# A change to a kernel

A Trainium2 kernel in raw Bass. Each change is traced through the code before it is run; then its result is given, and at the end why.

## The inputs

From the reference program:

~~~python
kernel_name = 'mk_metaformer_d2_conv_nchw128_13fca7'
~~~

The reference program's inputs, by name, type and shape:

~~~text
x: float32 [4, 128, 64, 64]
L0_conv_w_reduce: float32 [32, 128]
L0_conv_b_reduce: float32 [32]
L0_conv_w_span: float32 [392, 32]
L0_conv_b_span: float32 [392]
L0_ffn_sigma: float32 [16]
L0_ffn_phi: float32 [4096, 16]
L0_ffn_M_u: float32 [4, 3, 128, 128]
L0_ffn_M_phi_plus: float32 [4, 16, 128, 128]
L0_ffn_M_phi_minus: float32 [4, 16, 128, 128]
L0_ffn_log_weights: float32 [4]
L0_ffn_gumbel: float32 [4]
L1_conv_W_sp: float32 [16, 9]
L1_conv_b_sp: float32 [9]
L1_conv_W_o1: float32 [128, 8]
L1_conv_b_o1: float32 [8]
L1_conv_W_o2: float32 [8, 128]
L1_conv_b_o2: float32 [128]
L1_conv_W_i1: float32 [128, 8]
L1_conv_b_i1: float32 [8]
L1_conv_W_i2: float32 [8, 128]
L1_conv_b_i2: float32 [128]
L1_ffn_router_w: float32 [128, 8]
L1_ffn_router_b: float32 [8]
L1_ffn_expert_w: float32 [8, 128, 128]
L1_ffn_expert_b: float32 [8, 128]
~~~

## The kernel

This version passes the check below. Parts that the changes do not touch are left out, as marked.

~~~python
from contextlib import ExitStack
import numpy as np
import concourse.bass as bass
from concourse import mybir
F32 = mybir.dt.float32
BF16 = mybir.dt.bfloat16
ALU = mybir.AluOpType
ACT = mybir.ActivationFunctionType
AX = mybir.AxisListType
NB, C, H, W = 4, 128, 64, 64
T = H * W
P = 128
CH = 512
NCH = T // CH
NT = CH // P
# ... lines 16 to 18 left out
PADH, HW = PADW // 2, W // 2
HP = HW + 2 * PADH
NE = 8
KF = 16
KX = KF + 2
NF1, NF2, NA = 17, 128, 16
FT = 64
EPS_C, EPS_T = 1e-6, 1e-5
class Arena:
# ... lines 28 to 33 left out
    def sb(self, name, shape, dt=F32):
        return self.ctx.enter_context(self.nc.sbuf_tensor(f"{self.tag}_{name}", shape, dt))
    def ps(self, name, shape, dt=F32):
        return self.ctx.enter_context(self.nc.psum_tensor(f"{self.tag}_{name}", shape, dt))
    def sem(self, name):
        return self.ctx.enter_context(self.nc.semaphore(f"{self.tag}_{name}"))
# ... lines 40 to 44 left out
def prepare(nc, I, S):
    with Arena(nc, "prep") as A:
# ... lines 47 to 49 left out
        prio = A.sb("prio", [P, 4])
# ... lines 51 to 121 left out
            def step(ins):
                n[0] += 1
                ins.then_inc(dve_done, 1)
                v.wait_ge(dve_done, n[0])
# ... lines 126 to 167 left out
def normalise_in(nc, I, S, R):
    NQ, D = NB * NCH, 4
    with Arena(nc, "lnc") as A:
        ident = A.sb("ident", [P, P])
        wr = A.sb("wr", [P, P])
        rbias = A.sb("rbias", [P, 1])
        eps = A.sb("eps", [P, 1])
# ... lines 175 to 180 left out
        sd = A.sb("sd", [P, D, NT])
# ... lines 182 to 185 left out
        const_in = A.sem("const_in")
        x_in = [A.sem(f"x_in{k}") for k in range(D)]
        outs = [A.sem(f"outs{k}") for k in range(D)]
# ... lines 189 to 206 left out
        def _(sp):
# ... lines 208 to 210 left out
            for b in range(NB):
                for n in range(NCH):
# ... lines 213 to 215 left out
                    for t in range(NT):
                        r0 = PADH + 4 * n + 2 * (t // 2)
                        dst = S["XN"][r0:r0 + 2, :, t % 2, PADH:PADH + HW, b]
# ... lines 219 to 243 left out
        def _(act):
# ... lines 245 to 251 left out
            with act.Fori(0, NQ // D) as i:
# ... lines 253 to 258 left out
                for k in range(D):
# ... lines 260 to 262 left out
                    for t in range(NT):
                        m = act.activation(xn[:, k, t, :], xt[:, k, t, :], ACT.Identity,
                                           bias=nm[:, k, t:t + 1], scale=rs[:, k, t:t + 1])
# ... lines 266 to 271 left out
        def _(v):
            v.sem_inc(red_ready, 4 * D)
            v.wait_ge(const_in, 48)
            for i in range(NQ // D):
# ... lines 276 to 293 left out
                for k in range(D):
                    b, n = divmod(D * i + k, NCH)
                    v.wait_ge(reduced, D * i + k + 1 + D)
                    for t in range(NT):
                        u, y = divmod(t, 2)
                        dst = R[:, 2 * (n % 4) + u].rearrange("r (d j) (n b y z) -> r d j n b y z", d=2, n=2, b=NB, y=2)
                        v.tensor_scalar(dst[:, :, :, n // 4, b, y], pn[:, k, t * P:t * P + P].rearrange(
                            "r (d z j) -> r d j z", d=2, j=8), rbias[:], None, ALU.add).then_inc(red_ready, 1)
def involution(nc, I, S, R):
    NS, NPH = 8, 16
    ROW = 14
    K1 = ROW * 8
    with Arena(nc, "inv") as A:
        Wz = A.sb("wz", [97, NG, 2 * K1])
        mask = A.sb("mask", [P, 4])
        X = A.sb("x", [K1, 4, 2, 4, NB, C])
# ... lines 310 to 320 left out
        def rows_in(eng, band, s, row, tw):
            slot = ROW * (row % 8)
            src = S["XN"][16 * band + row, :, :, 8 * tw:8 * tw + ROW].rearrange("x y w b c -> w (x y) (b c)")
# ... lines 324 to 421 left out
        def _(v):
            v.wait_ge(w_in, 48)
            v.wait_ge(cleared, 1)
            for half in (0, 64):
                for rep in range(2):
                    dst = Wz[half:half + 33, :, K1 * rep:K1 * rep + K1].rearrange("r g (i j) -> r g i j", j=ROW)
                    v.tensor_copy(dst[:, :, 0:7, 0:7], ws[half:half + 33].rearrange(
                        "r g (i j) -> r g i j", j=7)).then_inc(windows, 1)
            for n in range(NPH):
                v.wait_ge(xo_in[n % 2], 32 * (n // 2) + 32)
                for tw in range(4):
# ... lines 433 to 435 left out
                    for g in range(4):
                        if g:
                            v.wait_ge(chosen, 4 * (4 * n + tw) + g)
                        src = pa[:, k, :, 64 * g:64 * g + 64].rearrange("c b (z x) -> c b z x", z=4)
                        v.scalar_tensor_tensor(o, src, mask[:, g:g + 1], o, ALU.mult, ALU.add).then_inc(chosen, 1)
HH = 8
def forward(nc, I, S):
    NU = NB * 2
    with Arena(nc, "fwd") as A:
        ident = A.sb("ident", [P, P])
        d1 = A.sb("d1", [P, 2 * P])
        eps = A.sb("eps", [P, 1])
# ... lines 448 to 455 left out
        sd = A.sb("sd", [P, 2, 16])
# ... lines 457 to 459 left out
        pf = A.ps("pf", [P, 4, CH])
        const_in, eps_ready = A.sem("const_in"), A.sem("eps_ready")
# ... lines 462 to 485 left out
        def _(v):
# ... lines 487 to 500 left out
            def body(n, k, more, i):
# ... lines 502 to 505 left out
                for c in range(4):
                    v.wait_ge(f_done, 8 * n + 2 * c + 2)
                    v.tensor_copy(so[:, 1, k, 2 * c:2 * c + 2, :].rearrange("p h m -> p (h m)"),
                                  pf[:, 2 * (c % 2) + 1, :]).then_inc(so_ready, 1)
            statistics(0, 0, 0)
            units(body)
            for n in range(2):
                v.wait_ge(f_done, 8 * NU + 2 * n + 2)
                v.tensor_copy(po[:, 1, 8 * n:8 * n + 8, :].rearrange("p h m -> p (h m)"),
                              pf[:, 2 * n + 1, 0:16 * KX]).then_inc(so_ready, 1)
        @block.scalar
        def _(act):
            act.sem_inc(u_ready, 2)
            act.sem_inc(so_ready, 2)
            act.sem_inc(so_a, 2)
            for half in range(2):
                for k in range(2):
                    act.sem_inc(s_out[half][k], 16)
            act.wait_ge(eps_ready, 1)
            def copy(n, k):
                for c in range(4):
                    act.wait_ge(turned, 4 * n + c + 1)
                    act.activation(xt[:, k, 2 * c:2 * c + 2].rearrange("q h p c -> q (h p c)"), pt[:, c],
                                   ACT.Copy).then_inc(xt_ready, 1)
            def normalise(n, k):
                act.wait_ge(mv_ready, n + 1)
                act.activation(sd[:, k], mv[:, k, :, 1], ACT.Sqrt, bias=eps[:]).then_inc(sd_ready, 1)
                act.wait_ge(nm_ready, n + 1)
                for t in range(16):
                    m = act.activation(u[:, k, t // 2, t % 2, :], xt[:, k, t // 2, t % 2, :], ACT.Identity,
                                       bias=nm[:, k, t:t + 1], scale=rs[:, k, t:t + 1])
                m.then_inc(u_ready, 1)
            def body(n, k, more, i):
# ... lines 539 to 542 left out
                for c in range(4):
                    act.wait_ge(f_done, 8 * n + 2 * c + 1)
                    act.activation(so[:, 0, k, 2 * c:2 * c + 2, :].rearrange("p h m -> p (h m)"),
                                   pf[:, 2 * (c % 2), :], ACT.Copy).then_inc(so_a, 1)
                for half, ready in ((0, so_a), (1, so_ready)):
                    act.wait_ge(ready, 4 * n + 6)
                    dst = S["SF"][:, 16 * half:16 * half + 16].rearrange("b f (l y h) m -> b y (f l) (h m)", y=2, l=8)
                    dst = dst[i, k] if isinstance(i, int) else dst[bass.ds(i, 1), k].rearrange("o q m -> (o q) m")
                    act.dma_start(dst, so[:, half, k].rearrange("p h m -> p (h m)")).then_inc(
# ... lines 552 to 555 left out
            for n in range(2):
                act.wait_ge(f_done, 8 * NU + 2 * n + 1)
                act.activation(po[:, 0, 8 * n:8 * n + 8, :].rearrange("p h m -> p (h m)"),
                               pf[:, 2 * n, 0:16 * KX], ACT.Copy).then_inc(so_a, 1)
# ... lines 560 to 568 left out
        def _(pe):
            pe.wait_ge(const_in, 48)
# ... lines 571 to 598 left out
def filters(nc, I, S):
    with Arena(nc, "flt") as A:
        sp_ = A.sb("sp", [P, 2, 2, 2 * KX])
        fw = A.sb("fw", [P, 2, 2, 2, NF2])
# ... lines 603 to 607 left out
        outs = [A.sem(f"outs{k}") for k in range(2)]
        v_done, chain, parts_ready = A.sem("v_done"), A.sem("chain"), A.sem("parts_ready")
# ... lines 610 to 612 left out
        def _(sp):
            for f in range(NF1):
# ... lines 615 to 619 left out
                sp.dma_start(fw[:, k], I["fw"][f].rearrange("b (p s f) -> b p s f", p=2, s=4)[:, :, 0:2]).then_inc(loads[k], 16)
        @block.tensor
        def _(pe):
            for f in range(NF1):
                k = f % 2
                pe.wait_ge(loads[k], 48 * (f // 2) + 48)
                if f >= 2:
                    pe.wait_ge(chain, 4 * (f - 1))
# ... lines 628 to 633 left out
        def _(v):
            n = [0]
            def step(ins):
                n[0] += 1
                ins.then_inc(chain, 1)
                v.wait_ge(chain, n[0])
            for f in range(NF1):
                k = f % 2
                v.wait_ge(v_done, f + 1)
                if f >= 2:
                    v.wait_ge(outs[k], 48 * (f // 2))
                split3(v, pv[:, k], tmp[:], parts[:, k, 0], parts[:, k, 1], parts[:, k, 2], step)
                v.sem_inc(parts_ready, 1)
        @block.scalar
        def _(act):
            for f in range(NF1):
                k = f % 2
                act.wait_ge(parts_ready, f + 1)
                for s in range(3):
                    act.dma_start(S["VS"][s, f].rearrange("k x c f -> k x (c f)"), parts[:, k, s]).then_inc(outs[k], 16)
            for k in range(2):
                act.wait_ge(outs[k], 48 * ((NF1 + 1 - k) // 2))
# ... lines 656 to 658 left out
def spectrum(nc, I, S):
    NTL = NF2 // FT
# ... lines 661 to 663 left out
    with Arena(nc, "spc") as A:
        AS = A.sb("as", [KROWS, 2, C, C], BF16)
        V = A.sb("v", [KROWS, 2, 2, 2, NF2], BF16)
        G = A.sb("g", [P, 2 * FT, C])
        U = A.sb("u", [P, 2, 9, NB, NF2])
        Ss = A.sb("s", [P, 2, 2, NB, 2 * C])
        F = A.sb("f", [P, 2, 2, 4, NF2])
        yo = A.sb("yo", [P, 2, FT // 4, C])
        pz = A.ps("pz", [P, 3, 2, 512])
        pu = A.ps("pu", [P, 2, 512])
        as_in = A.sem("as_in")
        in_v = [A.sem(f"in_v{k}") for k in range(2)]
        in_s = [A.sem(f"in_s{k}") for k in range(2)]
        u_done, u_ready = A.sem("u_done"), A.sem("u_ready")
        g_done, ga, gd = A.sem("g_done"), A.sem("ga"), A.sem("gd")
        y_done, ya, yd = A.sem("y_done"), A.sem("ya"), A.sem("yd")
        y_out = [A.sem(f"y_out{k}") for k in range(2)]
        block = A.ctx.enter_context(nc.Block())
        def y_at(h):
            return pz[:, h // 2, h % 2]
        def one(ap, i):
            if isinstance(i, int):
                return ap[i]
            n = len(ap.shape)
            names = [f"x{k}" for k in range(n)]
            return ap[bass.ds(i, 1)].rearrange(f"{' '.join(names)} -> ({names[0]} {names[1]}) {' '.join(names[2:])}")
        @block.gpsimd
        def _(sp):
            for g, part in enumerate(A_PARTS):
# ... lines 693 to 714 stand in the diff
        @block.tensor
        def _(pe):
            def second_step(f, k, unit):
                b, g = divmod(unit, 3)
                ph = 0 if g == 1 else 1
                fo = 2 if g == 0 else 0
                pe.wait_ge(u_ready, UB * f + unit + 1)
                for part in range(2):
                    m = pe.matmul(pu[:, unit % 2, 0:2 * NF2], Ss[:, k, part, b, ph * C:ph * C + C],
                                  F[:, k, part, fo:fo + 2].rearrange("b s f -> b (s f)"),
                                  start=part == 0, stop=part == 1)
                m.then_inc(u_done, 1)
            def make_g(f, k, t, x, last):
                n = NUN * f + 2 * t + x
                for p in range(NPR):
                    if p >= 3:
                        pe.wait_ge(ga, NPR * n + p - 2)
                        pe.wait_ge(gd, NPR * n + p - 2)
# ... lines 733 to 782 left out
        def _(act):
            act.sem_inc(u_ready, 2)
            act.sem_inc(yd, NH)
            act.sem_inc(y_done, 1)
            act.sem_inc(y_out[0], 64)
            act.sem_inc(y_out[1], 64)
            def u_out(f, k, unit):
                b, g = divmod(unit, 3)
                act.wait_ge(u_done, UB * f + unit + 1)
                src = pu[:, unit % 2, 0:2 * NF2].rearrange("d (s f) -> d s f", s=2)
                act.activation(U[:, k, g, b], src[:, 1], ACT.Copy, scale=-1.0)
                act.activation(U[:, k, 3 + g:9:3, b], src, ACT.Copy).then_inc(u_ready, 1)
            for unit in range(UB):
                u_out(0, 0, unit)
            def body(f, k, last):
                for t in range(NTL):
                    for x in range(2):
                        n = NUN * f + 2 * t + x
                        act.wait_ge(y_done, NH * n + 1)
                        for p in range(NPR):
                            act.wait_ge(g_done, NPR * n + p + 1)
                            act.activation(g_out(p, 0), g_in(p, 0), ACT.Copy).then_inc(ga, 1)
# ... lines 805 to 808 left out
                        if x == 0:
                            act.wait_ge(y_out[t], 64 * f + 64)
                            for h in range(NH):
                                act.wait_ge(y_done, NH * n + h + 2)
                                act.activation(yo[:, t, 4 * h:4 * h + 4, :].rearrange("p g e -> p (g e)"), y_at(h), ACT.Copy).then_inc(ya, 1)
            f_loop(act, body)
        @block.vector
        def _(v):
            def body(f, k, last):
                for t in range(NTL):
                    for x in range(2):
# ... lines 820 to 824 left out
                        if x == 1:
                            for h in range(NH):
# ... lines 827 to 829 left out
                                v.tensor_tensor(y, y_at(h), y, ALU.add).then_inc(yd, 1)
            f_loop(v, body)
        @block.sync
        def _(sp):
            dst = S["YD"].rearrange("f (t g j) r e -> f t j r g e", t=NTL, j=4)
            def body(f, k, last):
                for t in range(NTL):
                    sp.wait_ge(yd, NH * (NTL * f + t + 1) + NH)
                    for j in range(4):
                        sp.dma_start(one(dst[:, t, j], f), yo[32 * j:32 * j + YR, t]).then_inc(y_out[t], 16)
            f_loop(sp, body)
            for t in range(NTL):
                sp.wait_ge(y_out[t], 64 * NF1 + 64)
def inverse(nc, I, S):
    with Arena(nc, "ivs") as A:
# ... lines 845 to 850 left out
        t_done, tr, ti = A.sem("t_done"), A.sem("tr"), A.sem("ti")
# ... lines 852 to 860 left out
        def _(pool):
            def body(f, k, i):
                pool.wait_ge(t_done, 2 * f + 2)
                for part in range(2):
                    src = S["YD"][:, :, 3 * NB * part:3 * NB * part + 2 * NB].rearrange("f p r e -> f p (r e)")
                    pool.dma_start(Y[:, k, part].rearrange("p x m -> p (x m)"), at(src, f)).then_inc(loads[k], 16)
# ... lines 867 to 869 left out
        def _(pe):
            pe.sem_inc(t_done, 4)
# ... lines 872 to 882 left out
        def _(act):
            act.sem_inc(tr, 2)
            act.sem_inc(ti, 2)
            act.sem_inc(t_out[0], 32)
            act.sem_inc(t_out[1], 32)
            def body(f, k, i):
                act.wait_ge(t_out[k], 32 * i + 32)
                act.wait_ge(t_done, 2 * f + 5)
                act.activation(to[:, k, 0, :], pt[:, k, 0, :], ACT.Copy).then_inc(tr, 1)
# ... lines 892 to 908 left out
def tokens_back(nc, I, S, X):
    HB = 32
    D = 4
    with Arena(nc, "bck") as A:
# ... lines 913 to 915 left out
        const_in = A.sem("const_in")
# ... lines 917 to 925 left out
        def _(pool):
            src = S["TD"][0:32].rearrange("f (l h) m -> h (f l) m", l=4)
# ... lines 928 to 932 left out
        def _(pe):
            pe.sem_inc(x_done, D)
            pe.wait_ge(const_in, 32)
# ... lines 936 to 943 left out
        def _(v):
            v.sem_inc(x_added, 2)
            v.wait_ge(const_in, 32)
            with v.Fori(0, HB // D) as i:
                for k in range(D):
# ... lines 949 to 951 left out
                    v.tensor_tensor(xs, px[:, k % 2].rearrange("c (x b) q -> c x b q", x=2), xs, ALU.add).then_inc(x_added, 1)
def ln_tensor(pe, onesm, src, pm, pvar, sq, s, n, credit=0, depth=2):
    for j in range(depth):
        pe.wait_ge(s["src"], depth * n + j + 1 + credit)
        pe.wait_ge(s["d"], depth * n + j + 1)
        pe.matmul(pm[:, j], onesm[:], src(j), start=True, stop=True).then_inc(s["mean"], 1)
    for j in range(depth):
        pe.wait_ge(s["sq"], depth * n + j + 1)
        pe.wait_ge(s["sd"], depth * n + j + 1)
        pe.matmul(pvar[:, j], onesm[:], sq[:, j], start=True, stop=True).then_inc(s["var"], 1)
def ln_vector(v, src, pm, d, sd, out, s, n, depth=2):
    for j in range(depth):
        v.wait_ge(s["mean"], depth * n + j + 1)
        v.wait_ge(s["out"], depth * n + j + 1)
        v.tensor_tensor(d[:, j], src(j), pm[:, j], ALU.subtract).then_inc(s["d"], 1)
    for j in range(depth):
        v.wait_ge(s["rs"], depth * n + j + 1)
        v.tensor_tensor(out(j), d[:, j], sd[:, j], ALU.mult).then_inc(s["out"], 1)
def ln_scalar(act, d, sq, sd, pvar, eps, s, n, depth=2):
    for j in range(depth):
        act.wait_ge(s["d"], depth * n + j + 1 + depth)
        act.wait_ge(s["var"], depth * n + j + 1)
        act.activation(sq[:, j], d[:, j], ACT.Square).then_inc(s["sq"], 1)
    for j in range(depth):
        act.wait_ge(s["var"], depth * n + j + 1 + depth)
        act.wait_ge(s["out"], depth * n + j + 1)
        act.activation(sd[:, j], pvar[:, j], ACT.Ln, bias=eps[:]).then_inc(s["sd"], 1)
    for j in range(depth):
        act.wait_ge(s["sd"], depth * n + j + 1 + depth)
        act.activation(sd[:, j], sd[:, j], ACT.Exp, scale=-0.5).then_inc(s["rs"], 1)
def ln_sems(A, tag):
    return {k: A.sem(f"{tag}_{k}") for k in ("src", "mean", "d", "sq", "var", "sd", "rs", "out")}
def second_norm(nc, I, X, XN, pool4):
    NQ, D = NB * NCH, 4
    with Arena(nc, "ln2") as A:
        onesm = A.sb("onesm", [P, P])
        eps = A.sb("eps", [P, 1])
        d = A.sb("d", [P, D, CH])
        sq = A.sb("sq", [P, D, CH])
        sd = A.sb("sd", [P, D, CH])
        pm = A.ps("pm", [P, D, CH])
        pvar = A.ps("pvar", [P, D, CH])
        s = ln_sems(A, "s")
        set_up, pooled = A.sem("set_up"), A.sem("pooled")
# ... lines 996 to 999 left out
        def _(pool):
            pool.memset(onesm[:], 1.0 / C).then_inc(set_up, 1)
            pool.memset(eps[:], EPS_C).then_inc(set_up, 1)
            pool.sem_inc(s["src"], NQ)
            for name in ("d", "var", "sd", "out"):
                pool.sem_inc(s[name], D)
        @block.tensor
        def _(pe):
            pe.wait_ge(set_up, 2)
# ... lines 1009 to 1011 left out
        def _(act):
            act.wait_ge(set_up, 2)
# ... lines 1014 to 1023 left out
def gates(nc, I, XN, pool4, cosp, ci):
    with Arena(nc, "gat") as A:
# ... lines 1026 to 1035 left out
        ps = A.ps("ps", [P, 512])
        pq = A.ps("pq", [P, 512])
        pr = A.ps("pr", [P, 512])
        w_in, chain, pe_done = A.sem("w_in"), A.sem("chain"), A.sem("pe_done")
        block = A.ctx.enter_context(nc.Block())
        @block.sync
        def _(sp):
            for dst, name in ((wsp, "W_sp"), (bsp, "b_sp"), (wo1, "W_o1"), (bo1, "b_o1"), (wo2, "W_o2"),
                              (wi1, "W_i1"), (bi1, "b_i1"), (wi2, "W_i2"), (bi2, "b_i2")):
                sp.dma_start(dst[:], I[name]).then_inc(w_in, 16)
# ... lines 1046 to 1048 left out
        def _(v):
            n = [0]
            def step(ins):
                n[0] += 1
                ins.then_inc(chain, 1)
                v.wait_ge(chain, n[0])
# ... lines 1055 to 1072 left out
        def _(pe):
            pe.wait_ge(chain, 4)
            pe.wait_ge(w_in, 160)
            for b in range(NB):
                pe.matmul(ps[0:16, b:b + 1], p16[:, b], onek[:], start=True, stop=True)
            pe.matmul(ps[0:8, 8:8 + NB], wo1[:], gap[:], start=True, stop=True)
            pe.matmul(ps[0:8, 16:16 + NB], wi1[:], gap[:], start=True, stop=True).then_inc(pe_done, 1)
            pe.wait_ge(chain, 8)
# ... lines 1081 to 1085 left out
def image(nc, S, XN, ci):
    with Arena(nc, "img") as A:
        vr = A.sb("vr", [1, 4, CH])
        pv = A.ps("pv", [1, 4, CH])
# ... lines 1090 to 1093 left out
        def _(pe):
            for q in range(NB * NCH):
                if q >= 4:
                    pe.wait_ge(vr_ready, q - 3)
                pe.matmul(pv[:, q % 4], ci[:, q // NCH:q // NCH + 1], XN[:, CH * q:CH * q + CH],
                          start=True, stop=True).then_inc(v_done, 1)
        @block.scalar
        def _(act):
            for q in range(NB * NCH):
                act.wait_ge(v_done, q + 1)
                if q >= 4:
                    act.wait_ge(v_out[q % 4], 16 * (q // 4))
                act.activation(vr[:, q % 4], pv[:, q % 4], ACT.Copy).then_inc(vr_ready, 1)
        @block.sync
        def _(sp):
            for q in range(NB * NCH):
                b, n = divmod(q, NCH)
                sp.wait_ge(vr_ready, q + 1)
                sp.dma_start(S["VP"][8 * n + 1:8 * n + 9, b, 1:65],
                             vr[:, q % 4].rearrange("o (h w) -> o h w", w=W)).then_inc(v_out[q % 4], 16)
            for k in range(4):
                sp.wait_ge(v_out[k], 16 * (NB * NCH // 4))
# ... lines 1116 to 1313 stand in the diff
        cosp, ci = A.sb("cosp", [9, NB, C]), A.sb("ci", [P, NB])
        tokens_back(nc, I, S, X)
        with Arena(nc, "l1n") as B:
            XN = B.sb("xn", [P, NB * T])
            pool4 = B.sb("pool4", [P, NB * NCH * 32])
            second_norm(nc, I, X, XN, pool4)
            gates(nc, I, XN, pool4, cosp, ci)
            image(nc, S, XN, ci)
        experts(nc, I, S, X, cosp, out)
def first_mixer(nc, I, S):
    with Arena(nc, "mix") as A:
        R = A.sb("r", [P, 8, 16, P])
        normalise_in(nc, I, S, R)
        involution(nc, I, S, R)
STAGES = (prepare, first_mixer, forward, filters, spectrum, inverse, layer_one)
def tables():
    a, bl = np.arange(NA), np.arange(8)
    d1 = np.zeros((NA, 8, 2, 16, 8))
    th = 2 * np.pi * np.outer(a, np.arange(17)) / 32
    for k in bl:
        d1[:, k, 0, :, k] = np.cos(th[:, 0:16])
        d1[:, k, 1, 0, k] = np.cos(th[:, 16])
        d1[:, k, 1, 1:, k] = -np.sin(th[:, 1:16])
    b, f2 = np.arange(P), np.arange(NF2)
    fw = np.zeros((NF1, P, 2, 4, NF2))
    fi = np.zeros((NF1, NF2, 3, P))
    for f1 in range(NF1):
        f = f1 + 32 * f2
        for z in range(2):
            t = 2 * np.pi * (np.outer(b + z, f) % 4096) / 4096
            c, s = np.cos(t), np.sin(t)
            fw[f1, :, 0, 2 * z:2 * z + 2] = np.stack([c, -s], 1)
            if f1 not in (0, 16):
                fw[f1, :, 1, 2 * z:2 * z + 2] = np.stack([s, c], 1)
        t = 2 * np.pi * (np.outer(f, b) % 4096) / 4096
        w = (1.0 if f1 in (0, 16) else 2.0) / 4096
        fi[f1] = np.stack([np.cos(t), np.sin(t), -np.sin(t)], 1) * w
    d2 = np.zeros((32, 4, NA, 4))
    for k in range(4):
# ... lines 1353 to 1359 stand in the diff
    }
def delta():
    d = np.zeros((T, 2), np.float32)
    d[0:2, 0] = 1.0
    d[2, 1] = 1.0
    return d
def twice(a, at):
    r = np.zeros((len(a), P), np.float32)
    for o in (0, 64):
        r[:, o:o + 32] = a
        r[:, o + 32] = at
    return r
def layout(a):
    g = np.ascontiguousarray
    r = {
        "x": a["x"].reshape(NB, C, T), "w_reduce": twice(a["L0_conv_w_reduce"].T, 0.0), "b_reduce": twice(a["L0_conv_b_reduce"].reshape(1, -1), 1.0).T,
        "w_span": np.concatenate([a["L0_conv_w_span"].T, a["L0_conv_b_span"].reshape(1, -1)]).reshape(33, NG, TAPS),
        "sigma": a["L0_ffn_sigma"], "phix": np.concatenate([a["L0_ffn_phi"], delta()], 1), "Mu": a["L0_ffn_M_u"].transpose(0, 1, 3, 2),
        "Mpp": a["L0_ffn_M_phi_plus"].transpose(0, 1, 3, 2), "Mpm": a["L0_ffn_M_phi_minus"].transpose(0, 1, 3, 2), "lw": a["L0_ffn_log_weights"], "gum": a["L0_ffn_gumbel"],
        "W_sp": a["L1_conv_W_sp"], "b_sp": a["L1_conv_b_sp"].reshape(-1, 1), "W_o1": a["L1_conv_W_o1"],
        "b_o1": a["L1_conv_b_o1"].reshape(-1, 1), "W_o2": a["L1_conv_W_o2"], "b_o2": a["L1_conv_b_o2"],
        "W_i1": a["L1_conv_W_i1"], "b_i1": a["L1_conv_b_i1"].reshape(-1, 1), "W_i2": a["L1_conv_W_i2"],
        "b_i2": a["L1_conv_b_i2"].reshape(-1, 1), "router_w": a["L1_ffn_router_w"], "router_b": a["L1_ffn_router_b"],
        "expert_w": a["L1_ffn_expert_w"].transpose(1, 0, 2).reshape(C, NE * C), "expert_b": a["L1_ffn_expert_b"],
    }
    return {k: g(v) for k, v in r.items()}
def build(nc, I, out, stages):
    def dram(name, shape, dt=F32):
        return nc.dram_tensor(name, shape, dt).ap()
    S = {
# ... lines 1390 to 1393 left out
        "VS": dram("s_vs", [3, NF1, KX, 2, 2, NF2], BF16),
        "YD": dram("s_yd", [NF1, NF2, YR, C]), "TD": dram("s_td", [33, P, 2 * NB * C]),
# ... lines 1396 to 1402 left out
    arrays, I = {}, {}
    for name, a in layout({k: np.asarray(v) for k, v in inputs.items()}).items():
        arrays[f"in_{name}"] = a
        I[name] = nc.dram_tensor(f"in_{name}", a.shape, mybir.dt.from_np(a.dtype), kind="ExternalInput").ap()
# ... lines 1407 to 1409 left out
        I[name] = nc.dram_tensor(f"table_{name}", a.shape, F32, kind="ExternalInput").ap()
# ... lines 1411 to 1414 left out
~~~

## The check

Each version is built for the chip and then run in the instruction-level simulator with its race detector on. The run must end, and the outputs must be finite and agree with the reference within bounds. A version can fail by a data race, a semaphore race, a deadlock, NaN or inf, wrong values, a read of memory that it has not written, or a refusal by the build. The simulator fills memory that was never written with NaN and refuses most reads of bytes that still belong to an earlier tile. The race detector takes semaphore waits and drains, with what follows from them, as order. Queue order serves between TensorE's matmuls and transposes, except in the row-tile case below; on another engine it does not order a compute instruction's write after an earlier compute instruction's read, whatever the distance. It also counts as data races, when nothing orders them, two engines on one PSUM bank and 32-partition quadrant, reads included; two matmuls from different row tiles of one tiling mode into one bank and quadrant; and two Pool instructions in which different Q7 cores both read or both write the same 16 partitions, the cores being counted from each operand's start partition. A wait on an engine's compute instruction covers its earlier compute instructions. Most reads of SBUF or PSUM bytes last written under another tensor's name are refused, padding included.

## Change 1, to the kernel above

~~~diff
--- before.py
+++ after.py
@@ -693,22 +693,25 @@
                 for x in range(2):
                     sp.dma_start(AS[KX * g:KX * g + KX, x].rearrange("k e d -> k (e d)"),
                                  S["AS"][x, part].rearrange("k e d -> k (e d)")).then_inc(as_in, 16)
-            def load(f, k):
+            def load_filters(f, k):
                 for g, part in enumerate(V_PARTS):
                     sp.dma_start(V[KX * g:KX * g + KX, k].rearrange("k x c f -> k (x c f)"),
                                  one(S["VS"][part], f).rearrange("k x c f -> k (x c f)")).then_inc(in_v[k], 16)
+            def load_tokens(f, k):
                 sp.dma_start(F[:, k].rearrange("b p s f -> b (p s f)"), one(I["fw"], f)).then_inc(in_s[k], 16)
                 for part in range(2):
                     src = S["SF"].rearrange("n f b m -> f b n m")
                     sp.dma_start(Ss[:, k, part], one(src, f + 16 * part)).then_inc(in_s[k], 16)
-            load(0, 0)
-            load(1, 1)
+            for k in range(2):
+                load_tokens(k, k)
+                load_filters(k, k)
             with sp.Fori(0, NF1 // 2) as i:
                 for k in range(2):
                     f = 2 * i + k
                     sp.wait_ge(u_done, UB * (f + 1))
+                    load_tokens((f + 2) % NF1, k)
                     sp.wait_ge(g_done, NPR * NUN * (f + 1))
-                    load((f + 2) % NF1, k)
+                    load_filters((f + 2) % NF1, k)
             for k in range(2):
                 sp.wait_ge(in_v[k], 96 * (NF1 // 2 + 1))
                 sp.wait_ge(in_s[k], 48 * (NF1 // 2 + 1))
@@ -1116,198 +1119,267 @@
 def experts(nc, I, S, X, cosp, out):
     GR = 2048
     NGR, GC, GT = NB * T // GR, GR // CH, GR // P
-    NCHAIN = 20
+    NTILE = NGR * GT
     NM = NE - 2
+    LW = GT * NE + GT
     with Arena(nc, "moe") as A:
-        ident, onesm, eps = A.sb("ident", [P, P]), A.sb("onesm", [P, P]), A.sb("eps", [P, 1])
+        ident, cmat, eps = A.sb("ident", [P, P]), A.sb("cmat", [P, P]), A.sb("eps", [P, 1])
+        onec = A.sb("onec", [P, 1])
         ew, rw = A.sb("ew", [P, NE * C]), A.sb("rw", [P, NE])
         rb, prio = A.sb("rb", [P, NE]), A.sb("prio", [P, NE])
         eb = A.sb("eb", [P, GT, C])
-        v9, cs = A.sb("v9", [9, 32, W]), A.sb("cs", [9, C])
-        x3 = A.sb("x3", [P, GC, CH])
-        z = A.sb("z", [P, GC, CH])
-        d, sq, sd = A.sb("d", [P, 2, CH]), A.sb("sq", [P, 2, CH]), A.sb("sd", [P, 2, CH])
-        gb = A.sb("gb", [P, 8, GT, NE])
-        g1 = A.sb("g1", [P, 8, GT])
-        gt = A.sb("gt", [P, P])
+        v9 = A.sb("v9", [9, 2, 32, W])
+        x3 = A.sb("x3", [P, 2, GC, CH])
+        d = A.sb("d", [P, 2, GC, CH])
+        sq = A.sb("sq", [P, GC, CH])
+        gb = A.sb("gb", [P, 2, 9, GT, NE])
+        g1 = A.sb("g1", [P, 9, GT])
+        gt = A.sb("gt", [P, 2, P])
         yt = A.sb("yt", [P, 3, 2, C])
         fin = A.sb("fin", [P, 2, CH])
-        ex = A.ps("ex", [P, 6, CH])
+        ex = A.ps("ex", [P, 4, CH])
+        pd = A.ps("pd", [P, 2, CH])
         pl = A.ps("pl", [P, CH])
         pf = A.ps("pf", [P, CH])
-        pm, pvar = ex[:, 0:2], ex[:, 2:4]
-        const_in, set_up, v9_in = A.sem("const_in"), A.sem("set_up"), A.sem("v9_in")
-        s = ln_sems(A, "s")
-        cs_ready, conv_done, lg_done = A.sem("cs_ready"), A.sem("conv_done"), A.sem("lg_done")
-        arg_ready, exp_ready, gate_ready = A.sem("arg_ready"), A.sem("exp_ready"), A.sem("gate_ready")
-        gt_turned, gt_ready, chain = A.sem("gt_turned"), A.sem("gt_ready"), A.sem("chain")
-        begun = A.sem("begun")
+        const_in, set_up = A.sem("const_in"), A.sem("set_up")
+        v9_in = [A.sem(f"v9_in{k}") for k in range(2)]
+        conv_done, x3_ready, d_done = A.sem("conv_done"), A.sem("x3_ready"), A.sem("d_done")
+        d_ready, sq_ready, lv_done = A.sem("d_ready"), A.sem("sq_ready"), A.sem("lv_done")
+        r_step, arg_ready, exp_ready = A.sem("r_step"), A.sem("arg_ready"), A.sem("exp_ready")
+        gate_ready, gt_turned, gt_ready = A.sem("gate_ready"), A.sem("gt_turned"), A.sem("gt_ready")
+        chain, ex_done, begun = A.sem("chain"), A.sem("ex_done"), A.sem("begun")
         mixed, yt_used, fin_ready = A.sem("mixed"), A.sem("yt_used"), A.sem("fin_ready")
         outs = [A.sem(f"outs{k}") for k in range(2)]
         block = A.ctx.enter_context(nc.Block())
+        def logits(i):
+            return pl[:, LW * (i % 2):LW * (i % 2) + GT * NE]
+        def variance(i):
+            return pl[:, LW * (i % 2) + GT * NE:LW * (i % 2) + LW]
+        gt_at = pl[:, 2 * LW:2 * LW + P]
         @block.sync
         def _(sp):
-            for dst, src in ((ident[:], I["ident"]), (ew[:], I["expert_w"]), (rw[:], I["router_w"]),
+            for dst, src in ((ident[:], I["ident"]), (cmat[:], I["cmat"]), (ew[:], I["expert_w"]), (rw[:], I["router_w"]),
                              (rb[:], I["router_b"].partition_broadcast(P)), (prio[:], I["prio8"])):
                 sp.dma_start(dst, src).then_inc(const_in, 16)
             sp.wait_ge(set_up, 3)
             for t in range(GT):
                 sp.dma_start(eb[NE * t:NE * t + NE, t, :], I["expert_b"]).then_inc(const_in, 16)
-            dst = out.rearrange("b c (h n m) -> b h n c m", h=2, n=GC)
-            with sp.Fori(0, NGR) as i:
-                for n in range(GC):
-                    sp.wait_ge(fin_ready, GC * i + n + 3)
-                    sp.dma_start(dst[bass.ds(i // 2, 1), bass.ds(i % 2, 1), n].rearrange(
-                        "o a c m -> (o a c) m"), fin[:, n % 2]).then_inc(outs[n % 2], 16)
+            dst = out.rearrange("b c (n m) -> b n c m", m=CH)
+            for c in range(NGR * GC):
+                sp.wait_ge(fin_ready, 2 * c + 2)
+                sp.dma_start(dst[c // NCH, c % NCH], fin[:, c % 2]).then_inc(outs[c % 2], 16)
             for k in range(2):
-                sp.wait_ge(outs[k], 16 * NGR * GC // 2 + 16)
+                sp.wait_ge(outs[k], 16 * NGR * GC // 2)
         @block.gpsimd
         def _(pool):
             pool.memset(eb[:], 0.0).then_inc(set_up, 1)
-            pool.memset(onesm[:], 1.0 / C).then_inc(set_up, 1)
+            pool.memset(onec[:], 1.0 / C).then_inc(set_up, 1)
             pool.memset(eps[:], EPS_T).then_inc(set_up, 1)
-            for name in ("d", "var", "sd", "out"):
-                pool.sem_inc(s[name], 2)
-            pool.sem_inc(s["src"], 1)
-            pool.sem_inc(conv_done, GC)
-            pool.sem_inc(fin_ready, 2)
-            pool.sem_inc(yt_used, 2)
-            pool.sem_inc(mixed, 2 * NM)
             rows = S["VP"].rearrange("h b w -> b h w")
-            with pool.Fori(0, NGR) as i:
-                pool.wait_ge(conv_done, GC * i + GC)
+            for i in range(NGR):
+                if i >= 2:
+                    pool.wait_ge(conv_done, GC * (i - 1))
                 for ti in range(3):
-                    src = rows[bass.ds(i // 2, 1), bass.ds((i % 2) * 32 + ti, 32), :]
                     for tj in range(3):
-                        pool.dma_start(v9[3 * ti + tj:3 * ti + tj + 1], src[:, :, tj:tj + W]).then_inc(v9_in, 16)
+                        r0 = (i % 2) * 32 + ti
+                        pool.dma_start(v9[3 * ti + tj:3 * ti + tj + 1, i % 2],
+                                       rows[i // 2:i // 2 + 1, r0:r0 + 32, tj:tj + W]).then_inc(v9_in[i % 2], 16)
         @block.tensor
         def _(pe):
-            def final(i, t):
+            def conv(i, c):
+                if c == 0:
+                    pe.wait_ge(v9_in[i % 2], 144 * (i // 2) + 144)
+                if GC * i + c:
+                    pe.wait_ge(x3_ready, GC * i + c)
+                pe.matmul(pd[:, 0], cosp[:, i // 2], v9[:, i % 2, 8 * c:8 * c + 8].rearrange("p h w -> p (h w)"),
+                          start=True, stop=True).then_inc(conv_done, 1)
+            def centre(i, c):
+                pe.wait_ge(x3_ready, GC * i + c + 1)
+                if GC * i + c:
+                    pe.wait_ge(sq_ready, GC * i + c)
+                pe.matmul(pd[:, 1], cmat[:], x3[:, i % 2, c], start=True, stop=True).then_inc(d_done, 1)
+            def scores(i, c):
+                pe.wait_ge(d_ready, GC * i + c + 1)
+                pe.wait_ge(sq_ready, GC * i + c + 1)
+                for t in range(GC * c, GC * c + GC):
+                    o = P * (t % 4)
+                    pe.matmul(logits(i)[:, NE * t:NE * t + NE], d[:, i % 2, c, o:o + P], rw[:], start=True, stop=True)
+                    m = pe.matmul(variance(i)[:, t:t + 1], sq[:, c, o:o + P], onec[:], start=True, stop=True)
+                m.then_inc(lv_done, 1)
+            def final(idx):
+                i, t = divmod(idx, GT)
                 if t == 0:
                     pe.wait_ge(gt_ready, i + 1)
-                if t % 4 == 0:
-                    pe.wait_ge(fin_ready, GC * i + t // 4 + 2)
-                pe.wait_ge(mixed, NM * (GT * i + t) + 3 * NM)
+                if idx % 2 == 0 and idx >= 4:
+                    pe.wait_ge(fin_ready, idx // 2 - 1)
+                pe.wait_ge(mixed, NM * idx + NM)
                 o = pf[:, P * (t % 4):P * (t % 4) + P]
-                pe.matmul(o, yt[:, t % 3, 0], ident[:], start=True, stop=False)
-                pe.matmul(o, yt[:, t % 3, 1], ident[:], start=False, stop=False)
-                pe.matmul(o, eb[:, t], gt[:], start=False, stop=True).then_inc(yt_used, 1)
-            pe.wait_ge(const_in, 16 * (5 + GT))
+                pe.matmul(o, yt[:, idx % 3, 0], ident[:], start=True, stop=False)
+                pe.matmul(o, yt[:, idx % 3, 1], ident[:], start=False, stop=False)
+                pe.matmul(o, eb[:, t], gt[:, i % 2], start=False, stop=True).then_inc(yt_used, 1)
+            pe.wait_ge(const_in, 16 * (6 + GT))
             pe.wait_ge(set_up, 3)
-            with pe.Fori(0, NGR) as i:
-                pe.wait_ge(v9_in, 144 * i + 144)
-                pe.wait_ge(cs_ready, i + 1)
-                pe.wait_ge(fin_ready, GC * i + 2)
-                pe.wait_ge(mixed, NM * GT * i + 2 * NM)
-                for h in range(GC // 2):
-                    for j in range(2):
-                        n = 2 * h + j
-                        pe.wait_ge(s["src"], GC * i + n + 1)
-                        pe.matmul(pf[:], cs[:], v9[:, 8 * n:8 * n + 8, :].rearrange("p h w -> p (h w)"),
-                                  start=True, stop=True).then_inc(conv_done, 1)
-                    ln_tensor(pe, onesm, lambda j: x3[:, 2 * h + j], pm, pvar, sq, s, (GC // 2) * i + h, 1)
-                pe.wait_ge(s["out"], GC * i + GC + 2)
-                for t in range(GT):
-                    m = pe.matmul(pl[:, NE * t:NE * t + NE], z[:, t // 4, P * (t % 4):P * (t % 4) + P], rw[:],
-                                  start=True, stop=True)
-                m.then_inc(lg_done, 1)
-                for t in range(GT):
-                    if t >= 3:
-                        pe.wait_ge(mixed, NM * (GT * i + t))
-                    for k in range(2):
-                        m = pe.matmul(ex[:, 2 * (t % 3) + k], z[:, t // 4, P * (t % 4):P * (t % 4) + P],
-                                      ew[:, CH * k:CH * k + CH], start=True, stop=True)
-                    m.then_inc(lg_done, 1)
-                    if t == 1:
-                        pe.wait_ge(gate_ready, i + 1)
-                        pe.transpose(pl[:, P:2 * P], gb[:, 7].rearrange("p t e -> p (t e)"), ident[:]).then_inc(gt_turned, 1)
-                    if t >= 2:
-                        final(i, t - 2)
-                final(i, GT - 2)
-                final(i, GT - 1)
+            for c in range(GC):
+                conv(0, c)
+                centre(0, c)
+            for c in range(GC):
+                scores(0, c)
+            for idx in range(NTILE):
+                i, t = divmod(idx, GT)
+                if idx >= 2:
+                    pe.wait_ge(mixed, NM * (idx - 1))
+                for k in range(2):
+                    m = pe.matmul(ex[:, 2 * (idx % 2) + k], d[:, i % 2, t // 4, P * (t % 4):P * (t % 4) + P],
+                                  ew[:, CH * k:CH * k + CH], start=True, stop=True)
+                m.then_inc(ex_done, 1)
+                if t == 1:
+                    pe.wait_ge(gate_ready, i + 1)
+                    pe.transpose(gt_at, gb[:, i % 2, 7].rearrange("p t e -> p (t e)"), ident[:]).then_inc(gt_turned, 1)
+                if idx >= 2:
+                    final(idx - 2)
+                if i + 1 < NGR:
+                    if t < GC:
+                        conv(i + 1, t)
+                    if 1 <= t < GC + 1:
+                        centre(i + 1, t - 1)
+                    if 3 <= t < GC + 3:
+                        scores(i + 1, t - 3)
+            final(NTILE - 2)
+            final(NTILE - 1)
         @block.scalar
         def _(act):
-            act.sem_inc(outs[0], 16)
-            act.sem_inc(outs[1], 16)
+            def centred(i, c):
+                act.wait_ge(d_done, GC * i + c + 1)
+                if i >= 1:
+                    act.wait_ge(lv_done, GC * (i - 1) + c + 1)
+                act.activation(d[:, i % 2, c], pd[:, 1], ACT.Copy).then_inc(d_ready, 1)
+                act.activation(sq[:, c], pd[:, 1], ACT.Square).then_inc(sq_ready, 1)
+            def spread(i):
+                act.wait_ge(lv_done, GC * i + GC)
+                act.activation(g1[:, 8], variance(i), ACT.Ln, bias=eps[:]).then_inc(r_step, 1)
+                act.wait_ge(r_step, 2 * i + 1)
+                act.activation(g1[:, 8], g1[:, 8], ACT.Exp, scale=-0.5).then_inc(r_step, 1)
+            def softmax(i):
+                act.wait_ge(arg_ready, i + 1)
+                act.activation(gb[:, i % 2, 2], gb[:, i % 2, 1], ACT.Exp).then_inc(exp_ready, 1)
             act.wait_ge(set_up, 3)
-            with act.Fori(0, NGR) as i:
-                act.wait_ge(conv_done, GC * i + GC)
-                act.activation(cs[:], cosp[:, bass.ds(i // 2, 1), :].rearrange("p o c -> p (o c)"), ACT.Copy).then_inc(cs_ready, 1)
-                for h in range(GC // 2):
-                    ln_scalar(act, d, sq, sd, pvar, eps, s, (GC // 2) * i + h)
-                act.wait_ge(arg_ready, i + 1)
-                act.activation(gb[:, 2], gb[:, 1], ACT.Exp).then_inc(exp_ready, 1)
-                act.wait_ge(gate_ready, i + 1)
-                for t in range(GT):
-                    act.wait_ge(lg_done, (GT + 1) * i + t + 2)
-                    act.wait_ge(yt_used, GT * i + max(t, 2))
-                    for k in range(2):
-                        act.activation(yt[:, t % 3, k], ex[:, 2 * (t % 3) + k, 0:C], ACT.Identity,
-                                       scale=gb[:, 7, t, 4 * k:4 * k + 1]).then_inc(begun, 1)
-                    if t == 0:
-                        act.wait_ge(gt_turned, i + 1)
-                        act.activation(gt[:], pl[:, P:2 * P], ACT.Copy).then_inc(gt_ready, 1)
+            for c in range(GC):
+                centred(0, c)
+            spread(0)
+            softmax(0)
+            for idx in range(NTILE):
+                i, t = divmod(idx, GT)
+                if t == 0:
+                    act.wait_ge(gate_ready, i + 1)
+                if idx >= 3:
+                    act.wait_ge(yt_used, idx - 2)
+                act.wait_ge(ex_done, idx + 1)
+                for k in range(2):
+                    act.activation(yt[:, idx % 3, k], ex[:, 2 * (idx % 2) + k, 0:C], ACT.Identity,
+                                   scale=gb[:, i % 2, 8, t, 4 * k:4 * k + 1]).then_inc(begun, 1)
+                if t == 1:
+                    act.wait_ge(gt_turned, i + 1)
+                    act.activation(gt[:, i % 2], gt_at, ACT.Copy).then_inc(gt_ready, 1)
+                if i + 1 < NGR:
+                    if 1 <= t < GC + 1:
+                        centred(i + 1, t - 1)
+                    if t == 7:
+                        spread(i + 1)
+                    if t == 10:
+                        softmax(i + 1)
         @block.vector
         def _(v):
+            def add_conv(i, c):
+                v.wait_ge(conv_done, GC * i + c + 1)
+                o = GR * i + CH * c
+                v.tensor_tensor(x3[:, i % 2, c], X[:, o:o + CH], pd[:, 0], ALU.add).then_inc(x3_ready, 1)
+            n = [0]
+            def step(ins):
+                n[0] += 1
+                ins.then_inc(chain, 1)
+                v.wait_ge(chain, n[0])
             def bc(col):
                 return g1[:, col].rearrange("p (t o) -> p t o", o=1).to_broadcast([P, GT, NE])
             def row(a):
                 return a[:].rearrange("p (o e) -> p o e", o=1).to_broadcast([P, GT, NE])
-            def gate(i):
-                n = [0]
-                def step(ins):
-                    n[0] += 1
-                    ins.then_inc(chain, 1)
-                    v.wait_ge(chain, NCHAIN * i + n[0])
-                v.wait_ge(lg_done, (GT + 1) * i + 1)
-                step(v.tensor_tensor(gb[:, 0], pl[:, 0:GT * NE].rearrange("p (t e) -> p t e", e=NE), row(rb), ALU.add))
-                step(v.tensor_reduce(g1[:, 0], gb[:, 0], AX.X, ALU.max))
-                v.tensor_tensor(gb[:, 1], gb[:, 0], bc(0), ALU.subtract).then_inc(arg_ready, 1)
+            def gate_argument(i):
+                g = gb[:, i % 2]
+                v.wait_ge(lv_done, GC * i + GC)
+                v.wait_ge(r_step, 2 * i + 2)
+                step(v.tensor_tensor(g[:, 0], logits(i).rearrange("p (t e) -> p t e", e=NE), bc(8), ALU.mult))
+                step(v.tensor_tensor(g[:, 0], g[:, 0], row(rb), ALU.add))
+                step(v.tensor_reduce(g1[:, 0], g[:, 0], AX.X, ALU.max))
+                v.tensor_tensor(g[:, 1], g[:, 0], bc(0), ALU.subtract).then_inc(arg_ready, 1)
+            def gate_probability(i):
+                g = gb[:, i % 2]
                 v.wait_ge(exp_ready, i + 1)
-                step(v.tensor_reduce(g1[:, 1], gb[:, 2], AX.X, ALU.add))
+                step(v.tensor_reduce(g1[:, 1], g[:, 2], AX.X, ALU.add))
                 step(v.reciprocal(g1[:, 2], g1[:, 1]))
-                step(v.tensor_tensor(gb[:, 3], gb[:, 2], bc(2), ALU.mult))
-                for r, (src, col, hot) in enumerate(((3, 3, 6), (4, 5, 5))):
-                    step(v.tensor_reduce(g1[:, col], gb[:, src], AX.X, ALU.max))
-                    step(v.tensor_tensor(gb[:, 5], gb[:, src], bc(col), ALU.is_equal))
-                    step(v.tensor_tensor(gb[:, 5], gb[:, 5], row(prio), ALU.mult))
-                    step(v.tensor_reduce(g1[:, 4], gb[:, 5], AX.X, ALU.max))
-                    step(v.tensor_tensor(gb[:, hot], gb[:, 5], bc(4), ALU.is_equal))
-                    if r == 0:
-                        step(v.scalar_tensor_tensor(gb[:, 4], gb[:, 6], -2.0, gb[:, 3], ALU.mult, ALU.add))
+                step(v.tensor_tensor(g[:, 3], g[:, 2], bc(2), ALU.mult))
+            def gate_pick(i, src, col, hot):
+                g = gb[:, i % 2]
+                step(v.tensor_reduce(g1[:, col], g[:, src], AX.X, ALU.max))
+                step(v.tensor_tensor(g[:, 5], g[:, src], bc(col), ALU.is_equal))
+                step(v.tensor_tensor(g[:, 5], g[:, 5], row(prio), ALU.mult))
+                step(v.tensor_reduce(g1[:, 4], g[:, 5], AX.X, ALU.max))
+                step(v.tensor_tensor(g[:, hot], g[:, 5], bc(4), ALU.is_equal))
+            def gate_without_first(i):
+                g = gb[:, i % 2]
+                step(v.scalar_tensor_tensor(g[:, 4], g[:, 6], -2.0, g[:, 3], ALU.mult, ALU.add))
+            def gate_weights(i):
+                g = gb[:, i % 2]
                 step(v.tensor_tensor(g1[:, 6], g1[:, 3], g1[:, 5], ALU.add))
                 step(v.reciprocal(g1[:, 7], g1[:, 6]))
-                step(v.tensor_tensor(gb[:, 6], gb[:, 6], gb[:, 5], ALU.add))
-                step(v.tensor_tensor(gb[:, 6], gb[:, 6], gb[:, 3], ALU.mult))
-                v.tensor_tensor(gb[:, 7], gb[:, 6], bc(7), ALU.mult).then_inc(gate_ready, 1)
+                step(v.tensor_tensor(g[:, 6], g[:, 6], g[:, 5], ALU.add))
+                step(v.tensor_tensor(g[:, 6], g[:, 6], g[:, 3], ALU.mult))
+                step(v.tensor_tensor(g[:, 7], g[:, 6], bc(7), ALU.mult))
+                v.tensor_tensor(g[:, 8], g[:, 7], bc(8), ALU.mult).then_inc(gate_ready, 1)
                 v.wait_ge(gate_ready, i + 1)
-                assert n[0] == NCHAIN, n[0]
-            def finish_chunk(i, n):
-                v.wait_ge(yt_used, GT * i + 4 * n + 4 + 2)
-                v.wait_ge(outs[n % 2], 16 * (GC // 2 * i + n // 2) + 16)
-                v.tensor_tensor(fin[:, n % 2], x3[:, n], pf[:], ALU.add).then_inc(fin_ready, 1)
-            with v.Fori(0, NGR) as i:
-                for h in range(GC // 2):
-                    for n in (2 * h, 2 * h + 1):
-                        v.wait_ge(conv_done, GC * i + n + 1 + GC)
-                        v.tensor_tensor(x3[:, n], X[:, bass.ds(i * GR + n * CH, CH)], pf[:], ALU.add).then_inc(s["src"], 1)
-                    v.wait_ge(s["src"], GC * i + 2 * h + 3)
-                    ln_vector(v, lambda j: x3[:, 2 * h + j], pm, d, sd, lambda j: z[:, 2 * h + j], s, (GC // 2) * i + h)
-                gate(i)
-                for t in range(GT):
-                    v.wait_ge(lg_done, (GT + 1) * i + t + 2)
-                    for m in range(NM):
-                        k, e = m % 2, m // 2 + 1
-                        src, ge = ex[:, 2 * (t % 3) + k, C * e:C * e + C], gb[:, 7, t, 4 * k + e:4 * k + e + 1]
-                        if e == 1:
-                            v.wait_ge(begun, 2 * (GT * i + t) + k + 1)
-                        else:
-                            v.wait_ge(mixed, NM * (GT * i + t) + m - 1 + 2 * NM)
-                        v.scalar_tensor_tensor(yt[:, t % 3, k], src, ge, yt[:, t % 3, k],
-                                               ALU.mult, ALU.add).then_inc(mixed, 1)
-                    if t % 4 == 1 and t > 4:
-                        finish_chunk(i, t // 4 - 1)
-                finish_chunk(i, GC - 1)
+            def finish(h):
+                v.wait_ge(yt_used, 2 * h + 2)
+                c, o = h // 2, 256 * (h % 2)
+                if c >= 2:
+                    v.wait_ge(outs[c % 2], 16 * (c // 2))
+                v.tensor_tensor(fin[:, c % 2, o:o + 256], x3[:, c // GC % 2, c % GC, o:o + 256], pf[:, o:o + 256],
+                                ALU.add).then_inc(fin_ready, 1)
+            v.wait_ge(const_in, 16 * (6 + GT))
+            for c in range(GC):
+                add_conv(0, c)
+            gate_argument(0)
+            gate_probability(0)
+            gate_pick(0, 3, 3, 6)
+            gate_without_first(0)
+            gate_pick(0, 4, 5, 5)
+            gate_weights(0)
+            for idx in range(NTILE):
+                i, t = divmod(idx, GT)
+                v.wait_ge(ex_done, idx + 1)
+                for m in range(NM):
+                    k, e = m % 2, m // 2 + 1
+                    src, ge = ex[:, 2 * (idx % 2) + k, C * e:C * e + C], gb[:, i % 2, 8, t, 4 * k + e:4 * k + e + 1]
+                    if e == 1:
+                        v.wait_ge(begun, 2 * idx + k + 1)
+                    else:
+                        v.wait_ge(mixed, NM * idx + m - 1)
+                    v.scalar_tensor_tensor(yt[:, idx % 3, k], src, ge, yt[:, idx % 3, k],
+                                           ALU.mult, ALU.add).then_inc(mixed, 1)
+                if idx % 2 == 1 and idx >= 3:
+                    finish((idx - 3) // 2)
+                if i + 1 < NGR:
+                    if t < GC:
+                        add_conv(i + 1, t)
+                    if t == 8:
+                        gate_argument(i + 1)
+                    if t == 11:
+                        gate_probability(i + 1)
+                    if t == 12:
+                        gate_pick(i + 1, 3, 3, 6)
+                    if t == 13:
+                        gate_without_first(i + 1)
+                        gate_pick(i + 1, 4, 5, 5)
+                    if t == 14:
+                        gate_weights(i + 1)
+            finish(NTILE // 2 - 1)
 def layer_one(nc, I, S, out):
     with Arena(nc, "l1") as A:
         X = A.sb("x", [P, NB * T])
@@ -1353,7 +1425,7 @@
         d2[0:17, k, :, k] = np.cos(2 * np.pi * np.outer(np.arange(17), a) / 32)
         d2[17:, k, :, k] = -np.sin(2 * np.pi * np.outer(np.arange(1, 16), a) / 32)
     return {
-        "ident": np.eye(P), "mask": np.kron(np.tile(np.eye(4), (2, 1)), np.ones((16, 1))), "d1": d1.reshape(P, 2 * P), "fw": fw.reshape(NF1, P, 8 * NF2),
+        "ident": np.eye(P), "cmat": np.eye(P) - 1.0 / C, "mask": np.kron(np.tile(np.eye(4), (2, 1)), np.ones((16, 1))), "d1": d1.reshape(P, 2 * P), "fw": fw.reshape(NF1, P, 8 * NF2),
         "fi": fi.reshape(NF1, NF2, 3 * P), "d2": d2.reshape(P, 64),
         "prio": np.tile(np.array([4.0, 3.0, 2.0, 1.0]), (P, 1)),
         "prio8": np.tile(np.arange(8.0, 0.0, -1.0), (P, 1)),
~~~

### Trace

1. Hunks.
- `spectrum`: `load` splits into `load_filters` (`V`, `in_v`) and `load_tokens` (`F`, `Ss`, `in_s`); each follows one of the two waits.
- `experts`: unrolled pipeline over `NTILE` = 128 tiles (NGR 8, GC 4, GT 16, NM 6, LW 144). New `cmat`, `onec`; `v9`, `x3`, `d`, `gb`, `gt` double-buffered. PSUM `ex` 4 banks, `pd` 2, `pl`, `pf`. New semaphores, pre-increments removed.
- `tables`: adds `cmat` = I − 1/C.

2. `spectrum`. `second_step` reads `Ss`, `F` and increments `u_done`; `load_tokens` follows `u_done >= UB*(f+1)`. `load_filters` follows both waits. Totals stay 48 and 96 per load. The TensorE waits on `in_s`, `in_v` are in lines left out. Closed on the printed lines.

3. Space. PSUM: 4+2+1+1 = 8 banks; `gt_at` ends at column 288+128 = 416 < 512. SBUF per partition in KiB: `X` 64, `cosp` 2, `eb` 8, `ew` 4, `v9` 16, `x3` 16, `d` 16, `sq` 8, `gb` 9, `yt` 3, `fin` 4, `gt` 1, small ones about 2. About 153, well under 208.

4. Constants. Six loads plus 16 `eb` loads give 352 = `16 * (6 + GT)`; TensorE and VectorE wait for it. `onec`, `eps` follow `set_up >= 3`. `v9` slot i%2 reload waits `conv_done >= 4(i-1)`, the convs of group i−2; the reader waits `144*(i//2)+144`, nine DMAs per group. Consistent.

5. Bank `pd[:,0]`: conv q waits `x3_ready >= q`, the add waits `conv_done >= q+1`. Bank `pd[:,1]`: `centre` q waits `sq_ready >= q`, which covers both ScalarE reads; `centred` waits `d_done >= q+1`. Strict alternation in both. `sq[:, c]` rewrite waits `lv_done >= 4(i-1)+c+1`. `d[:, i%2, c]` was last read by `ex` matmuls of group i−2, issued before the `centre` whose `d_done` is awaited, so covered.

6. Bank `pl` now holds logits and variance of two groups and `gt_at`, all on 128 partitions. The Trainium skill, "PSUM — Partial Sum Buffer", states that two engines on one bank and quadrant collide even at disjoint columns and even read against read. Question: are all accesses to `pl` ordered? Group 0:
- `scores(0,·)` (TensorE), then `spread(0)` after `lv_done >= 4`, then the logits read after `r_step >= 2`. Ordered.
- Transpose at t=1 waits `gate_ready >= 1`, after the logits read. Ordered.
- The `gt` copy waits `gt_turned >= 1`.
- `scores(1,0)` at t=3 writes columns 144 onward. Is it after the `gt` copy? `final(0)`, issued at idx 2, waits `gt_ready >= 1`; also `sq_ready >= 5` comes from `centred(1,0)`, issued after the copy. Closed.
- `spread(1)` at t=7 waits `lv_done >= 8`; `gate_argument(1)` waits `r_step >= 4`; the next transpose at idx 17 waits `gate_ready >= 2`. Last group (i=7) has only transpose and copy. Bank `pl` is clean.

7. Banks `ex`: tile idx uses banks 2(idx%2)+k. TensorE at idx waits `mixed >= 6(idx-1)`, all mixes of tile idx−2; those waited `begun >= 2idx+k+1`, so ScalarE reads are covered too. ScalarE reads bank k before VectorE m=k; ScalarE on bank 1 beside VectorE on bank 0 is legal. `yt[:, idx%3]` rewrite waits `yt_used >= idx-2`, `final(idx-3)`. The chain wait `6idx+m-1` covers instruction m−2, the previous writer of `yt[..., k]`. Sound.

8. Bank `pf` ([P, 512] fp32, one bank). The removed code drained a whole chunk and held `final` with `t % 4 == 0: wait fin_ready`. New lines:
- `final(idx)`: `if idx % 2 == 0 and idx >= 4: pe.wait_ge(fin_ready, idx // 2 - 1)`, then `mixed >= 6idx+6`, writes columns 128(t%4).
- `finish(h)`: waits `yt_used >= 2h+2`, reads `pf[:, o:o + 256]`, issued by VectorE after the mixes of idx = 2h+3.

First trip. `finish(0)` reads columns 0–255 after VectorE tile 3, needing `final(1)` complete. `final(2)` writes columns 256–383, issued at TensorE idx 4. Is `final(2)` ordered with `finish(0)`?
- Does `finish(0)` come first? `final(2)` has argument 2 < 4, so no `fin_ready` wait; it waits `mixed >= 18` (tile 2). The `ex` matmul of idx 4 before it waits `mixed >= 18` too. `conv(1,3)` at t=3 waits `x3_ready >= 7`, an add at VectorE t=2; `centre(1,2)` waits the same. All are VectorE instructions issued before `finish(0)`. Nothing holds `final(2)` behind it.
- Does `final(2)` come first? VectorE before `finish(0)` waits `ex_done >= 4` (the `ex` matmul of idx 3), `begun >= 8` (ScalarE idx 3, which waited `yt_used >= 1`, `ex_done >= 4`, and earlier `d_done >= 6`, the `centre` at t=2), `conv_done >= 7` (t=2), and `yt_used >= 2`. All are TensorE instructions issued before idx 4. Nothing holds `finish(0)` behind `final(2)`.

So a TensorE write to columns 256–383 and a VectorE read of columns 0–255 of the same bank, on all four quadrants, have no order.

Middle trip: `finish(5)` (columns 256–511, after tile 13) against `final(12)` (columns 0–127). `final(12)` waits `fin_ready >= 5`, which is `finish(4)` only. The byte reuse is guarded; the bank is not. Last such pair: `finish(62)` against `final(126)`, which waits `fin_ready >= 62`, `finish(61)`. The odd finals are ordered: `final(3)` follows `mixed >= 24` and the `ex` wait of idx 5, also 24, which precede `finish(0)` as well, so `final(3)` is unordered with `finish(0)` too; the start of this sentence is corrected accordingly. The check counts such pairs as a data race.

9. Remaining places. `x3[:, 0, c]` rewrite: `add_conv(2,0)` at VectorE idx 16; its last reader `finish(1)` ran at idx 5, with `chain` self-waits between, and the reader of c=3, `finish(7)` at idx 17, precedes `add_conv(2,3)` at idx 19 with `mixed` waits on later VectorE instructions between. Covered. `g1[:, 8]`: `spread(i+1)` at ScalarE t=7 follows `gate_ready >= i+1` at t=0, the last reader. `fin`: output DMA waits `fin_ready >= 2c+2`; rewrite waits `outs >= 16*(c//2)`; final totals 256 = 16 DMAs per slot. `finish` runs for h=0..62 in the loop and 63 after.

10. Deadlock. Prologue: conv(0,1) needs add(0,0); `centre(0,1)` needs `centred(0,0)`; both available. `spread(1)` at ScalarE t=7 needs `scores(1,3)` at TensorE t=6, which needs `centred(1,3)` at t=4. `softmax` at t=10 needs `gate_argument` at VectorE t=8. ScalarE idx 16 needs `gate_weights` at VectorE idx 14. No cycle.

11. Values. `cmat` is symmetric, so `d` = x − mean; variance is the per-token mean of `sq`; logits are scaled by `bc(8)`; `gb[...,8]` folds the scale into expert weights while the bias uses `gb[...,7]`. Equivalent to the earlier form. Each VectorE instruction takes one PSUM input.

12. Weighing. The one fault found is the sharing of bank `pf` between `final(2h+2)` and `finish(h)`. It is missing order in the semaphore graph, present on every schedule, first at `finish(0)` in the last stage; earlier stages show no fault in printed lines. The forecast is a data race of the PSUM bank-conflict kind.

Verdict before the run: it fails with a data race (chance of passing: 5 in 100).

### Result

The version failed with a data race.

~~~text
PsumBankConflict: PSUM bank conflict (core 0): PE WRITE(moe_pf) and the earlier DVE READ(moe_pf) both use PSUM bank 7, partitions 0-31, and nothing orders them: the earlier instruction is DVE instruction #2569 and engine PE is only synchronized with DVE instructions through #2562.
Prior Instruction I-16919 : DVE TensorTensor wait:S[moe_yt_used]>=2 out=[dt.float32@moe_fin_set:[[1024, 128], [1, 256]]] in=[dt.float32@moe_x3_set:[[4096, 128], [1, 256]], dt.float32@moe_pf_set:[[512, 128], [1, 256]]] op=AluOpType.add  update:S[moe_fin_ready]++1
Current Instruction I-14737 :  PE Matmult wait:S[moe_mixed]>=18 out=[dt.float32@moe_pf_set+256:[[512, 128], [1, 128]]] in=[dt.float32@moe_ident_set:[[128, 128], [1, 128]], dt.float32@moe_yt_set+512:[[768, 128], [1, 128]]] start_tensor_calc=True stop_tensor_calc=False tile_size=(128, 128) tile_position=(0, 0) 
~~~

## Trying a fix

Trace step 8 found this: I-16919, waiting `moe_yt_used >= 2`, is `finish(0)`; I-14737, waiting `moe_mixed >= 18` and writing `moe_pf` from column 256, is `final(2)`. A repair has to wait per bank: every even `final` from 2 on needs `fin_ready >= idx // 2`.

~~~diff
--- before.py
+++ after.py
@@ -1211,6 +1211,6 @@
                 if t == 0:
                     pe.wait_ge(gt_ready, i + 1)
-                if idx % 2 == 0 and idx >= 4:
-                    pe.wait_ge(fin_ready, idx // 2 - 1)
+                if idx % 2 == 0 and idx >= 2:
+                    pe.wait_ge(fin_ready, idx // 2)
                 pe.wait_ge(mixed, NM * idx + NM)
                 o = pf[:, P * (t % 4):P * (t % 4) + P]
~~~

`final(2h+2)` now follows `finish(h)`, the odd final follows it in the TensorE queue, and `finish` already waits for the finals before it, so `pf` alternates. The new wait at TensorE tile 2h+4 needs VectorE tile 2h+3, which needs TensorE work already issued, ScalarE tile 2h+3 and, from `finish(4)` on, the output DMA of an earlier chunk, so no cycle appears. The last one needs `fin_ready >= 63`, which `finish(62)` gives inside the loop. PSUM stays at eight banks. The remaining risk is a fault hidden later in `experts`. Chance of passing: 88 in 100.

The patched version passed the check.

The pass confirms the pairing of each even `final` with the `finish` before it; the patched version was not run on a chip. The wait cures the fault: `final(2h+2)` now follows `finish(h)` in bank `pf`. It gives up the overlap of that read with the next final. Draining a whole chunk in one `finish` and waiting once a chunk, as the removed lines did, would be another mend (not run); a wait once a chunk beside the half-chunk `finish` would leave the race. The pipeline and the `spectrum` split stay.

## Why change 1 failed

The deciding rule stands in the check and in the Trainium skill, "PSUM — Partial Sum Buffer": two engines must not use one bank and quadrant at once, even at disjoint columns. Before the change, `fin_ready >= GC * i + t // 4 + 2`, less two pre-increments, held each chunk behind the previous whole-bank read.

A chip would be harmed whenever the two accesses overlap: that page reports status 1004 and wrong read data (not run).

The trace in hindsight. The forecast was right; step 8 decided it. In step 8 the words "The odd finals are ordered" do not hold in general: `final(13)` waits `mixed >= 84`, whose mixes are issued before `finish(5)`, and nothing orders that pair. The claim "`final(3)` is unordered with `finish(0)` too" is false as well. `centre(1,3)`, issued at TensorE idx 4 before `final(3)`, waits `x3_ready >= 8`; that increment comes from `add_conv(1,3)`, which VectorE issues after `finish(0)`, so the pair is ordered. "Last such pair" is also off: `final(127)` waits `mixed >= 768`, the mixes issued before `finish(62)`, and is a later unordered pair. Step 2 left the TensorE waits on `in_s` and `in_v` open; the patched version keeps the split of `load` and passed. No second fault showed.

To carry over. When a change lets one engine drain part of a PSUM tile while TensorE fills another part, check whether both parts lie in one 2 KiB bank and quadrant. A wait that guards only the reused columns leaves such a pair unordered.
